# A change to a kernel

A Trainium2 kernel in raw Bass. Each change is traced through the code before it is run; then its result is given, and at the end why.

## The inputs

From the reference program:

~~~python
kernel_name = 'mk_vit_tower_cls_d1_tok_img1024_r4_1972a4'
~~~

The reference program's inputs, by name, type and shape:

~~~text
x: float32 [32, 64, 256, 4]
cls_tok: float32 [1, 1, 256]
L0_tok_Wq_w: float32 [64, 64]
L0_tok_Wq_b: float32 [64]
L0_tok_Wk_w: float32 [64, 64]
L0_tok_Wk_b: float32 [64]
L0_tok_Wv_w: float32 [64, 64]
L0_tok_Wv_b: float32 [64]
L0_tok_w_bias: float32 [256, 256]
L0_tok_out_w: float32 [256, 256]
L0_tok_out_b: float32 [256]
L0_tok_ln_g: float32 [256]
L0_tok_ln_b: float32 [256]
L0_tok_local_mask: bool [256, 256]
L0_attn_Wq: float32 [256, 256]
L0_attn_Wkv: float32 [256, 1280]
L0_attn_Wout: float32 [1024, 256]
L0_ffn_g1: float32 [256]
L0_ffn_Wq: float32 [256, 256]
L0_ffn_Wdkv: float32 [256, 128]
L0_ffn_Wuk: float32 [128, 256]
L0_ffn_Wuv: float32 [128, 256]
L0_ffn_Wo: float32 [256, 256]
L0_ffn_g2: float32 [256]
L0_ffn_gate_w: float32 [256, 8]
L0_ffn_w1: float32 [8, 256, 512]
L0_ffn_w2: float32 [8, 512, 256]
~~~

## The kernel

This version passes the check below. Parts that the changes do not touch are left out, as marked.

~~~python
from contextlib import ExitStack
import numpy as np
import concourse.bass as bass
from concourse import mybir
class Names:
    pass
F32 = mybir.dt.float32
F32R = mybir.dt.float32r
BF16 = mybir.dt.bfloat16
U8 = mybir.dt.uint8
I32 = mybir.dt.int32
U32 = mybir.dt.uint32
# ... lines 13 to 15 left out
P = 128
F, L, H = 64, 256, 4
MODEL = F * H
KT = MODEL // P
LT = L // P
SEQ = L + 1
# ... lines 22 to 26 left out
NEXP, HID = 8, 512
MT = HID // P
TOKT, TOKW = 5, 128
CHUNK = 66 * P
ROW = MODEL + 2
# ... lines 32 to 37 left out
def sbuf(nc, ctx, name, shape, dt=F32):
    return ctx.enter_context(nc.sbuf_tensor(name, shape, dt))
# ... lines 40 to 42 left out
def sems(nc, ctx, *names):
    held = [nc.alloc_semaphore(n) for n in names]
    ctx.callback(release, nc, held)
    return held
# ... lines 47 to 51 left out
def load_constants(nc, v, a):
    with ExitStack() as ctx:
# ... lines 54 to 80 left out
        ps = ctx.enter_context(nc.psum_tensor("ps0", [P, 8, 512], F32))
        (zeroed, tables, ld_bd, ld_w, ld_mask, ld_bias, ld_cls, ld_vcls, st_vcls, mask_f, wb_ready, wbT, bias_split,
         cls_stats, cls_norm, cls_T, cls_Tc, cls_proj, cls_sq, cls_ss, cls_rn, cls_unit, ld_qk, cls_mul, cls_sum,
         cls_pair, cls_step, cls_v, identr, cls_lift, cls_rstd, powers) = sems(
# ... lines 85 to 88 left out
        block = ctx.enter_context(nc.Block())
        @block.sync
        def _(sp):
# ... lines 92 to 108 left out
            for hh in range(2):
                rows = slice(hh * F, (hh + 1) * F)
                sp.dma_start(v.wkv_bd[rows, hh * F:(hh + 1) * F], a.wkT).then_inc(ld_bd, 16)
                sp.dma_start(v.wkv_bd[rows, P + hh * F:P + (hh + 1) * F], a.wvT).then_inc(ld_bd, 16)
                sp.dma_start(v.wq_bd[rows, hh * F:(hh + 1) * F], a.wqT).then_inc(ld_bd, 16)
# ... lines 114 to 136 left out
        def _(pool):
# ... lines 138 to 203 left out
        def _(act):
            act.wait_ge(wbT, 1)
            for s in range(LT):
                act.activation(v.ewT[:, s, :], ps[:, s, 0:L], ACT.Exp)
            act.wait_ge(cls_proj, 1)
            act.activation(sq[:, 0:512], ps[0:1, 3, :], ACT.Square).then_inc(cls_sq, 1)
            act.activation(sq[:, 512:1536], ps[0:1, 4:6, :].rearrange("p a n -> p (a n)"),
                           ACT.Square).then_inc(cls_sq, 1)
        @block.vector
        def _(dve):
# ... lines 214 to 218 left out
            dve.tensor_scalar(rstd[:, 1:2], mv[:, 1:2], LN_EPS, None, ALU.add).then_inc(cls_stats, 1)
# ... lines 220 to 250 left out
            dve.tensor_reduce(ss[:, 0:32], sq[:, 0:512].rearrange("p (g d) -> p g d", d=DK), AX.X,
                              ALU.add).then_inc(cls_ss, 1)
            dve.tensor_reduce(ss[:, 32:48], sq[:, 512:1536].rearrange("p (g d) -> p g d", d=DV), AX.X,
                              ALU.add).then_inc(cls_ss, 1)
# ... lines 255 to 271 left out
            dve.tensor_reduce(sums[:], qkw[:].rearrange("p w (h d) -> p w h d", d=DK), AX.X, ALU.add).then_inc(cls_sum, 1)
# ... lines 273 to 289 left out
            dve.tensor_reduce(pcr[:], pcm[:], AX.X, ALU.add).then_inc(cls_step, 1)
# ... lines 291 to 298 left out
        def _(pe):
            pe.wait_ge(tables, 1)
            pe.wait_ge(wb_ready, 1)
            for s in range(LT):
                for t in range(LT):
                    last = pe.transpose(ps[:, s, t * P:(t + 1) * P], wb[:, t, s * P:(s + 1) * P], v.ident[:])
            last.then_inc(wbT, 1)
            pe.wait_ge(cls_norm, 1)
            for k in range(KT):
                last = pe.transpose(ps[:, 2, k:k + 1], cn[:, k * P:(k + 1) * P], v.ident[0:1, 0:1])
            last.then_inc(cls_T, 1)
            pe.wait_ge(cls_Tc, 1)
            for k in range(KT):
                pe.matmul(ps[0:1, 3, :], cnT[:, k:k + 1], v.wqk[:, k, :], start=k == 0, stop=k == KT - 1)
            for n in range(2):
                for k in range(KT):
                    last = pe.matmul(ps[0:1, 4 + n, :], cnT[:, k:k + 1], v.wv[:, k, n * 512:(n + 1) * 512],
                                     start=k == 0, stop=k == KT - 1)
            last.then_inc(cls_proj, 1)
def mixer_and_attention(nc, v, a, nb):
    with ExitStack() as ctx:
# ... lines 320 to 373 left out
        ps = ctx.enter_context(nc.psum_tensor("psA", [P, 8, 512], F32))
        (x_loaded, x2_ready, q_done, kv_done, eq_done, ek_done, ev_done, den_done, den_t, den_r, num_done, y_done,
         hpre_done, ln_stats, ln_rooted, ln_done, h1_done, ln2_stats, ln2_rooted, xn_done, xn_T, xT_done) = sems(
# ... lines 377 to 379 left out
        (kT_done, kT_copied, k_sq, cls_done, prl_done, racl_done, k_lift, k_inv, v_done, v_sq, v_ss, v_lift, v_rn, v_c,
         v_ready, p_sq, p_hi, p_ready, acl_done, qT_done, qT_copied, q_sq, qn_done, q_lift, q_inv) = sems(
# ... lines 382 to 384 left out
        (sim_done, relu_done, prob_done, av_done, o_copied, o_sq, o_ss, ss_done, cleared) = sems(
            nc, ctx, "sim_done", "relu_done", "prob_done", "av_done", "o_copied", "o_sq", "o_ss", "ss_done", "cleared")
        (o_low, o_lift, o_rooted, o_norms, o_tanh, o_scale, sc_turned, sc_hi, sc_split, sc_spread, oT_done, out_done,
         h2_done, h2_stored, h1_kept, pool_step) = sems(
            nc, ctx, "o_low", "o_lift", "o_rooted", "o_norms", "o_tanh", "o_scale", "sc_turned", "sc_hi", "sc_split",
            "sc_spread", "oT_done", "out_done", "h2_done", "h2_stored", "h1_kept", "pool_step")
        block = ctx.enter_context(nc.Block())
# ... lines 392 to 394 left out
        VPIECES = ((0, 0, 4), (0, 1, 7), (1, 0, 5), (1, 1, 4))
# ... lines 396 to 407 left out
        def _(sp):
            def load_x(j):
                src = x_flat[bass.ds(j, 1)].rearrange("n c m -> c (n m)")
                sp.dma_start(xraw[0:F, 4:4 + L * H], src).then_inc(x_loaded, 16)
                sp.dma_start(xraw[F:P, 3:3 + L * H], src).then_inc(x_loaded, 16)
            def store(i):
                sp.wait_ge(h2_done, i + 1)
                sp.dma_start(a.hs[bass.ds(i, 1)].rearrange("n p m -> p (n m)"), h2[:]).then_inc(h2_stored, 16)
            load_x(0)
            sp.wait_ge(x2_ready, 1)
            load_x(1)
            with sp.Fori(2, nb) as j:
                at, done = sp.snap(j), sp.snap(j - 2)
                sp.wait_ge(x2_ready, j)
                load_x(at)
                store(done)
            store(nb - 2)
            store(nb - 1)
            sp.wait_ge(h2_stored, 16 * nb + 1)
        @block.gpsimd
        def _(pool):
# ... lines 429 to 433 left out
            def keep_h1(i, d):
                need(pool, h2_done, i)
                pool.wait_ge(h1_done, LT * i + LT)
                pool.sem_inc(pool_step, 1)
                pool.tensor_copy(h1k[:], h1[:, d]).then_inc(h1_kept, 1)
            def class_parts(j, e):
# ... lines 440 to 443 left out
                pool.sem_inc(pool_step, 1)
# ... lines 445 to 483 left out
        def _(act):
# ... lines 485 to 584 left out
        def _(dve):
            def layer_norm_stats(j, src, st, mvt, rs, sem):
# ... lines 587 to 593 left out
                dve.tensor_scalar(rs[:, 0], mvt[:, :, 1], LN_EPS, None, ALU.add).then_inc(sem, 1)
# ... lines 595 to 604 left out
            def denominators(j):
                dve.wait_ge(den_done, j + 1)
                dve.wait_ge(eq_done, j + 1)
                dve.scalar_tensor_tensor(den[:], eq[:], 1.0, ps[:, BDEN, :].rearrange("p (a n) -> p a n", a=2),
                                         ALU.add, ALU.mult).then_inc(den_t, 1)
                dve.wait_ge(den_t, j + 1)
                dve.reciprocal(rden[:], den[:]).then_inc(den_r, 1)
            def mixed_rows(j):
                dve.wait_ge(den_r, j + 1)
                dve.wait_ge(num_done, j + 1)
                dve.tensor_tensor(yT[:], ps[:, BNUM, :].rearrange("p (a n) -> p a n", a=2), rden[:],
                                  ALU.mult).then_inc(y_done, 1)
# ... lines 617 to 623 left out
            def first_norm(j, e):
# ... lines 625 to 627 left out
                for t in range(LT):
                    dve.scalar_tensor_tensor(h1[:, e, t], ln[:, t], rstd[:, 1, t:t + 1], v.b_ln[:], ALU.mult,
                                             ALU.add).then_inc(h1_done, 1)
# ... lines 631 to 644 left out
            def value_sums(j, n):
                t, half, _ = VPIECES[n]
                dve.wait_ge(v_sq, 4 * j + n + 1)
                dve.tensor_reduce(vss[:, t, 8 * half:8 * half + 8], vsq[:, n % 2].rearrange("p (g d) -> p g d", d=DV),
                                  AX.X, ALU.add).then_inc(v_ss, 1)
# ... lines 650 to 702 left out
            def result(i):
# ... lines 704 to 706 left out
                dve.tensor_tensor(h2[:], ps[:, BOUT, :], h1k[:].rearrange("p t n -> p (t n)"), ALU.add).then_inc(h2_done, 1)
# ... lines 708 to 792 left out
            dve.sem_inc(h2_stored, 1)
# ... lines 794 to 799 left out
        def _(pe):
# ... lines 801 to 837 left out
            def mixer_output(j):
                pe.wait_ge(y_done, j + 1)
# ... lines 840 to 897 left out
            def sim(i, d, p):
# ... lines 899 to 903 left out
                for t in range(LT):
                    for hh in range(2):
                        rows = slice(32 * (2 * g + hh), 32 * (2 * g + hh) + 32)
# ... lines 907 to 1050 left out
def class_tokens(nc, v, a, nb):
    NP = PAIRS * nb
    NT = NP // P
    with ExitStack() as ctx:
# ... lines 1055 to 1062 left out
        on = sbuf(nc, ctx, "b_on", [P, PAIRS, nb])
# ... lines 1064 to 1075 left out
        base = sbuf(nc, ctx, "b_base", [nb, MODEL])
        ps = ctx.enter_context(nc.psum_tensor("psB", [P, 8, 512], F32))
        (squared, norms_sum, norms, tanhed, scaled, unit, attn_out, h2_done, stat, y_done, ysq_done, rms, hn_done,
         hn_T, hT_done, c_done, cT_done, kv_done, v_copied, k_copied, vT_done, v_turned, spread, sc_turned,
         o_done, x_done, stored, lifted, rooted) = sems(
# ... lines 1081 to 1085 left out
        block = ctx.enter_context(nc.Block())
        oc = v.oclsT[:].rearrange("p a b -> p (a b)")
        @block.sync
        def _(sp):
            sp.wait_ge(v_copied, 1)
            sp.dma_start(a.vcls_mla[0:nb], vrow[:]).then_inc(stored, 16)
            sp.wait_ge(x_done, 2)
            rows = a.xs[0:nb * SEQ].rearrange("(n s) d -> n s d", s=SEQ)[:, 0, :]
            sp.dma_start(rows, x[:]).then_inc(stored, 16)
            rows = a.bs[0:nb * SEQ].rearrange("(n s) d -> n s d", s=SEQ)[:, 0, :]
            sp.dma_start(rows, base[:]).then_inc(stored, 16)
            sp.wait_ge(stored, 48)
        @block.gpsimd
        def _(pool):
            pool.wait_ge(lifted, 2)
            power(pool, nrm[:], ssum[:], v.root).then_inc(norms, 1)
            power(pool, rnm[:], ssm[:], v.inv_root).then_inc(norms, 1)
            pool.wait_ge(stat, 3)
            power(pool, rstd[:, 0:1], rstd[:, 4:5], v.inv_root).then_inc(rooted, 1)
            pool.wait_ge(rms, 2)
            power(pool, rstd[:, 3:4], rstd[:, 2:3], v.inv_root).then_inc(rooted, 1)
        @block.scalar
        def _(act):
            act.activation(sq[:], oc, ACT.Square).then_inc(squared, 1)
            act.wait_ge(norms, 1)
            act.activation(th[:], nrm[:], ACT.Tanh).then_inc(tanhed, 1)
            act.wait_ge(y_done, 1)
            act.activation(ysq[:], y[:], ACT.Square).then_inc(ysq_done, 1)
        @block.vector
        def _(dve):
# ... lines 1116 to 1126 left out
            dve.tensor_tensor(h2c[:], ps[0:nb, 1, 0:MODEL], v.cls32[0:nb, :], ALU.add).then_inc(h2_done, 1)
# ... lines 1128 to 1132 left out
            dve.tensor_scalar(rstd[:, 4:5], mv[:, 1:2], LN_EPS, None, ALU.add).then_inc(stat, 1)
            dve.wait_ge(rooted, 1)
            dve.tensor_scalar(y[:], h2c[:], mv[:, 0:1], rstd[:, 0:1], ALU.subtract, ALU.mult).then_inc(y_done, 1)
            dve.wait_ge(ysq_done, 1)
            dve.tensor_reduce(rstd[:, 1:2], ysq[:], AX.X, ALU.add).then_inc(rms, 1)
            dve.wait_ge(rms, 1)
            dve.tensor_scalar(rstd[:, 2:3], rstd[:, 1:2], 1.0 / MODEL, RMS_EPS, ALU.mult, ALU.add).then_inc(rms, 1)
# ... lines 1140 to 1148 left out
            dve.tensor_scalar(v.kclsT[:], ps[:, 6, 0:GROUPS * nb].rearrange("p (g n) -> p g n", g=GROUPS), v.onerow[:, 0:1],
                              None, ALU.add).then_inc(k_copied, 1)
# ... lines 1151 to 1157 left out
            dve.tensor_tensor(x[:], ps[0:nb, 7, 0:MODEL], y[:], ALU.add).then_inc(x_done, 1)
            dve.wait_ge(x_done, 1)
            dve.tensor_tensor(base[:], x[:], h2c[:], ALU.add).then_inc(x_done, 1)
        @block.tensor
        def _(pe):
# ... lines 1163 to 1197 left out
def latent_attention(nc, v, a, nb):
    with ExitStack() as ctx:
# ... lines 1200 to 1224 left out
        on = sbuf(nc, ctx, "m_on", [P, LT, MODEL])
        oT = sbuf(nc, ctx, "m_oT", [P, KT, L])
        x = sbuf(nc, ctx, "m_x", [P, LT, MODEL])
        base = sbuf(nc, ctx, "m_base", [P, LT, MODEL])
# ... lines 1229 to 1231 left out
        ps = ctx.enter_context(nc.psum_tensor("psC", [P, 8, 512], F32))
        (pad_done, preset, h2_loaded, vc_loaded, stored, ln_stats, rooted, y_done, kept, hn_done, hn_T, hT_done, lat_done,
         cT_done, k_done, k_copied, v_done, v_copied, q_done, q_copied, kcls_done, pool_step) = sems(
# ... lines 1235 to 1237 left out
        (s_done, max_done, nm_done, qx_done, t_done, c_done, exp_done, pc_done, pv_done, o_copied, back_done, rec_done,
         on_done, on_turned, oT_done, wo_done, x_done, base_done) = sems(
# ... lines 1240 to 1242 left out
        block = ctx.enter_context(nc.Block())
# ... lines 1244 to 1258 left out
        def _(sp):
            def load_h2(j, d, loaded):
                need(sp, h2_loaded, loaded)
                sp.dma_start(h2[:, d].rearrange("p t n -> p (t n)"),
                             a.hs[bass.ds(j, 1)].rearrange("n p m -> p (n m)")).then_inc(h2_loaded, 16)
# ... lines 1264 to 1268 left out
            def results(i, done):
                sp.wait_ge(x_done, done)
                sp.dma_start(xs_rows[bass.ds(i, 1)].rearrange("n (t p) d -> p (n t) d", p=P), x[:]).then_inc(stored, 16)
                sp.wait_ge(base_done, done)
                sp.dma_start(bs_rows[bass.ds(i, 1)].rearrange("n (t p) d -> p (n t) d", p=P),
                             base[:]).then_inc(stored, 16)
# ... lines 1275 to 1290 left out
            sp.dma_start(a.xs[nb * SEQ:nb * SEQ + pad].rearrange("(p r) d -> p (r d)", p=zparts), zrow[:]).then_inc(stored, 16)
            sp.dma_start(a.bs[nb * SEQ:nb * SEQ + pad].rearrange("(p r) d -> p (r d)", p=zparts), zrow[:]).then_inc(stored, 16)
# ... lines 1293 to 1299 left out
            sp.wait_ge(stored, 32 * nb + 32)
        @block.gpsimd
        def _(pool):
            def roots(j):
                pool.wait_ge(ln_stats, 8 * j + 8)
                power(pool, scale[:], below[:], v.inv_root).then_inc(rooted, 1)
            def keep(j, d):
                need(pool, base_done, j - 1)
                pool.wait_ge(y_done, LT * j + LT)
                pool.sem_inc(pool_step, 1)
                pool.tensor_tensor(hyk[:, d], h2[:, d], y[:], ALU.add).then_inc(kept, 1)
                pool.tensor_copy(yk[:, d], y[:]).then_inc(kept, 1)
            def sample(i, d, before, behind):
                if behind == 2:
                    roots(i + 2)
                if behind:
                    keep(i + 1, 1 - d)
            pool.memset(vc[:], 0.0).then_inc(preset, 1)
            pool.memset(V[:], 0.0).then_inc(preset, 1)
            pool.wait_ge(preset, 2)
            pool.affine_select(out=vc[:], in_=vc[:], compare_op=ALU.not_equal, fill=1.0, base=-DK,
                               pattern=[[0, 2], [0, GROUPS], [1, P]], channel_multiplier=-32).then_inc(preset, 1)
            pool.memset(V[:, :, :, :, DK:DK + 1], 1.0).then_inc(preset, 1)
            pool.memset(nm[:], 0.0).then_inc(preset, 1)
            pool.memset(zrow[:], 0.0).then_inc(pad_done, 1)
            roots(0)
            keep(0, 0)
            roots(1)
            samples(pool, sample, lambda i, d: None)
        @block.scalar
        def _(act):
# ... lines 1331 to 1401 left out
        def _(dve):
            def norm_stats(j, d):
# ... lines 1404 to 1411 left out
                dve.tensor_scalar(below[:, 0], mv[:, :, 1], LN_EPS, None, ALU.add).then_inc(ln_stats, 1)
# ... lines 1413 to 1417 left out
                dve.tensor_scalar(below[:, 1], share[:], RMS_EPS, None, ALU.add).then_inc(ln_stats, 1)
            def normalise(j, d):
                dve.wait_ge(rooted, j + 1)
                need(dve, kept, 2 * j)
                for t in range(LT):
                    dve.tensor_scalar(y[:, t], h2[:, d, t], mv[:, t, 0:1], scale[:, 0, t:t + 1], ALU.subtract,
                                      ALU.mult).then_inc(y_done, 1)
                need(dve, hn_T, j)
                dve.wait_ge(y_done, LT * j + LT)
# ... lines 1427 to 1429 left out
            def class_keys(j, d):
                dve.tensor_copy(kT[:, d, :, 0], v.kclsT[:, :, bass.ds(j, 1)].rearrange("p a b -> p (a b)")).then_inc(kcls_done, 1)
                dve.tensor_copy(kb[:, d], v.kblk[:, bass.ds(j, 1)].rearrange("p a g h -> p (a g) h")).then_inc(kcls_done, 1)
# ... lines 1433 to 1438 left out
            def lower_queries(i, d, g):
                dve.wait_ge(nm_done, 4 * i + g + 1)
                dve.tensor_tensor(qx[:, g % 2], ps[:, OB + g % 2, L:2 * L], qT[:, d, g], ALU.add).then_inc(qx_done, 1)
# ... lines 1442 to 1450 left out
            def result(i, d):
                dve.wait_ge(wo_done, i + 1)
                dve.wait_ge(stored, 32 * i + 32)
                dve.wait_ge(kept, 2 * i + 2)
                out = ps[:, BB, :].rearrange("p (t n) -> p t n", t=LT)
                dve.tensor_tensor(x[:], out, yk[:, d], ALU.add).then_inc(x_done, 1)
                dve.tensor_tensor(base[:], out, hyk[:, d], ALU.add).then_inc(base_done, 1)
# ... lines 1458 to 1492 left out
        def _(pe):
# ... lines 1494 to 1532 left out
            def scores(i, d, g):
# ... lines 1534 to 1544 left out
                for t in (1, 0):
                    cols, keys_t = (slice(0, SEQ), SEQ) if t else (slice(SEQ, SEQ + 1 + P), 1 + P)
                    for h in range(4):
                        rows = slice(32 * h, 32 * h + 32)
# ... lines 1549 to 1563 left out
            def lowered_scores(i, d, g):
                pe.wait_ge(qx_done, 4 * i + g + 1)
                for t in range(LT):
                    for h in range(4):
                        rows = slice(32 * h, 32 * h + 32)
# ... lines 1569 to 1679 left out
def load_experts(nc, v, a):
    with ExitStack() as ctx:
        NST = 4
        stage = sbuf(nc, ctx, "w_stage", [P, NST, KT * HID])
        w_loaded = sems(nc, ctx, *[f"w_loaded{n}" for n in range(NST)])
        hi_done, lo_done, g_loaded, misc = sems(nc, ctx, "w_hi", "w_lo", "g_loaded", "d_misc")
        block = ctx.enter_context(nc.Block())
        parts = [(v.w1h, v.w1l, e) for e in range(NEXP)] + [(v.w2h, v.w2l, e) for e in range(NEXP)]
        @block.sync
        def _(sp):
            sp.dma_start(v.g2[:], a.g2.partition_broadcast(P)).then_inc(g_loaded, 16)
            sp.dma_start(v.gate[:], a.gate_w.rearrange("(k p) e -> p k e", p=P)).then_inc(g_loaded, 16)
            for n, (h, _, e) in enumerate(parts):
                if n >= NST:
                    sp.wait_ge(lo_done, n - NST + 1)
                if h is v.w1h:
                    src = a.w1[e].rearrange("(k p) n -> p k n", p=P)
                    dst = stage[:, n % NST].rearrange("p (k n) -> p k n", k=KT)
                else:
                    src = a.w2[e].rearrange("(m p) d -> p m d", p=P)
                    dst = stage[:, n % NST].rearrange("p (m d) -> p m d", m=MT)
                sp.dma_start(dst, src).then_inc(w_loaded[n % NST], 16)
            sp.wait_ge(g_loaded, 32)
        @block.scalar
        def _(act):
            for n, (h, _, e) in enumerate(parts):
                act.wait_ge(w_loaded[n % NST], 16 * (n // NST + 1))
                act.activation(h[:, e], stage[:, n % NST], ACT.Copy).then_inc(hi_done, 1)
        @block.gpsimd
        def _(pool):
            pool.memset(v.inv_root_d[:], -0.5)
            pool.memset(v.zeros[:], 0.0).then_inc(misc, 1)
            pool.iota(v.token_no[:], pattern=[[P, v.groups * TOKT + 1]], base=0, channel_multiplier=1).then_inc(misc, 1)
            pool.memset(v.ones_d[:], 1.0)
            for e in range(NEXP):
                pool.memset(v.region[:, e:e + 1], float(e * v.rows_e))
            pool.iota(v.tile_no[:], pattern=[[1, v.tile_no.shape[1]]], base=0, channel_multiplier=0)
            pool.memset(v.lower[:], 1.0).then_inc(misc, 1)
            pool.memset(v.before[:], 1.0).then_inc(misc, 1)
# ... lines 1719 to 1727 stand in the diff
                               pattern=[[1, NEXP], [-1, NEXP]], channel_multiplier=0)
            pool.affine_select(out=v.before[:], in_=v.before[:], compare_op=ALU.is_gt, fill=0.0, base=0,
                               pattern=[[1, P]], channel_multiplier=-1)
            pool.affine_select(out=v.identd[:], in_=v.identd[:], compare_op=ALU.not_equal, fill=1.0, base=0,
                               pattern=[[-1, P]], channel_multiplier=1)
        @block.vector
        def _(dve):
            for n, (h, l, e) in enumerate(parts):
                dve.wait_ge(hi_done, n + 1)
                dve.tensor_tensor(l[:, e], stage[:, n % NST], h[:, e].bitcast(F32), ALU.subtract).then_inc(lo_done, 1)
def route(nc, v, a, groups):
    with ExitStack() as ctx:
# ... lines 1740 to 1742 left out
        tn = sbuf(nc, ctx, "d_tn", [P, 2, 2, TOKT, ROW])
# ... lines 1744 to 1752 left out
        second = sbuf(nc, ctx, "d_second", [P, TOKT, NEXP])
# ... lines 1754 to 1759 left out
        idx = sbuf(nc, ctx, "d_idx", [P, 2, 2, TOKT], U32)
        ps = ctx.enter_context(nc.psum_tensor("psR", [P, 8, 512], F32))
        x_loaded = sems(nc, ctx, "r_x0", "r_x1")
        (x_sq, rms, rooted, tn_done, t_T, tT_done, lg_done, lg_copied, ranked, chosen, eb_done, ex_done, counted,
         placed, slots, gates, step, idle_clear, rows_out) = sems(
            nc, ctx, "r_x_sq", "r_rms", "r_rooted", "r_tn", "r_t_T", "r_tT", "r_lg", "r_lg_copied", "r_ranked",
            "r_chosen", "r_eb", "r_ex", "r_counted", "r_placed", "r_slots", "r_gates", "r_step", "r_idle", "r_rows")
        block = ctx.enter_context(nc.Block())
        xs = a.xs[0:groups * TOKT * P].rearrange("(c t p) d -> c p t d", t=TOKT, p=P)
        @block.sync
        def _(sp):
            for n in range(v.idle_rows // P):
                r = NEXP * v.rows_e + n * P
                sp.dma_start(v.xg[r:r + P], v.zeros[:]).then_inc(idle_clear, 16)
            for g in range(groups):
                if g >= 2:
                    sp.wait_ge(tn_done, 2 * TOKT * (g - 1))
                    sp.wait_ge(x_sq, TOKT * (g - 1))
                sp.dma_start(x[:, g % 2], xs[g]).then_inc(x_loaded[g % 2], 16)
            sp.wait_ge(idle_clear, 16 * (v.idle_rows // P))
        @block.gpsimd
        def _(pool):
            def root(g):
                pool.wait_ge(rms, g + 1)
                power(pool, ms[:, g % 2, 2], ms[:, g % 2, 1], v.inv_root_d).then_inc(rooted, 1)
            root(0)
            root(1)
            for g in range(groups):
                pool.wait_ge(slots, g + 1)
                for t in range(TOKT):
                    for s in range(2):
                        sent = 2 * (TOKT * g + t) + s
                        if sent:
                            pool.wait_ge(rows_out, 16 * sent)
                        pool.indirect_dma_start(
                            v.xg, bass.IndirectOffsetOnAxis(ap=idx[:, g % 2, s, t:t + 1], axis=0),
                            tn[:, g % 2, s, t], None).then_inc(rows_out, 16)
                if g + 2 < groups:
                    root(g + 2)
            pool.wait_ge(rows_out, 32 * TOKT * groups)
        @block.scalar
        def _(act):
            def squares(g):
                act.wait_ge(x_loaded[g % 2], 16 * (g // 2 + 1))
                if g:
                    act.wait_ge(x_sq, TOKT * g)
                for t in range(TOKT):
                    act.activation(xsq[:, t], x[:, g % 2, t], ACT.Square,
                                   accum_out=ms[:, g % 2, 0, t:t + 1]).then_inc(x_sq, 1)
            squares(0)
            squares(1)
            for g in range(groups):
                act.wait_ge(t_T, g + 1)
                for n in range(3):
                    cols = min(512, TOKT * MODEL - 512 * n)
                    b = 3 * (g % 2) + n
                    act.activation(tT[:, b, 0:cols], ps[:, b, 0:cols], ACT.Copy).then_inc(tT_done, 1)
                act.wait_ge(lg_done, g + 1)
                if g >= 2:
                    act.wait_ge(ranked, g - 1)
                act.activation(lg[:, g % 2], ps[:, 6, 0:TOKT * NEXP].rearrange("p (t e) -> p t e", t=TOKT),
                               ACT.Copy).then_inc(lg_copied, 1)
                act.wait_ge(eb_done, g + 1)
                act.activation(ex[:, g % 2], eb[:, g % 2], ACT.Exp).then_inc(ex_done, 1)
                if g + 2 < groups:
                    act.wait_ge(rooted, g + 1)
                    squares(g + 2)
        @block.vector
        def _(dve):
            def mean_square(g):
                dve.wait_ge(x_sq, TOKT * g + TOKT)
                dve.tensor_scalar(ms[:, g % 2, 1], ms[:, g % 2, 0], 1.0 / MODEL, RMS_EPS, ALU.mult,
                                  ALU.add).then_inc(rms, 1)
            def rms_norm(g):
                dve.wait_ge(rooted, g + 1)
                if g >= 2:
                    dve.wait_ge(t_T, g - 1)
                    dve.wait_ge(rows_out, 32 * TOKT * (g - 1))
                for t in range(TOKT):
                    for s in range(2):
# ... lines 1840 to 1846 stand in the diff
            rms_norm(0)
            mean_square(1)
            for g in range(groups):
                s = STEPS * g
                dve.wait_ge(lg_copied, g + 1)
                one_e = lg[:, g % 2].unsqueeze(3).to_broadcast([P, TOKT, NEXP, NEXP])
                other = lg[:, g % 2].unsqueeze(2).to_broadcast([P, TOKT, NEXP, NEXP])
# ... lines 1854 to 1863 left out
                dve.tensor_tensor(gt[:], gt[:], eqm[:], ALU.add).then_inc(step, 1)
                dve.wait_ge(step, s + 5)
                dve.tensor_reduce(rank[:], gt[:], AX.X, ALU.add).then_inc(step, 1)
# ... lines 1867 to 1872 left out
                dve.tensor_tensor(second[:], exs[:], sab[:, 1], ALU.mult).then_inc(step, 1)
                dve.wait_ge(step, s + 9)
                dve.tensor_reduce(eb[:, g % 2], second[:], AX.X, ALU.add).then_inc(eb_done, 1)
                if g + 1 < groups:
# ... lines 1877 to 1879 left out
                dve.tensor_tensor(pos[:], ps[:, 7, 0:TOKT * NEXP].rearrange("p (t e) -> p t e", t=TOKT),
                                  v.fill[:, g % 2].unsqueeze(1).to_broadcast([P, TOKT, NEXP]),
                                  ALU.add).then_inc(step, 1)
                dve.tensor_tensor(v.fill[:, (g + 1) % 2], ps[:, 7, TOKT * NEXP:(TOKT + 1) * NEXP], v.fill[:, g % 2],
                                  ALU.add).then_inc(placed, 1)
# ... lines 1885 to 1888 left out
                dve.tensor_reduce(slot[:], posab[:], AX.X, ALU.add).then_inc(step, 1)
# ... lines 1890 to 1892 left out
                dve.tensor_scalar(es[:], ex[:, g % 2], 1.0, None, ALU.add).then_inc(step, 1)
                dve.wait_ge(step, s + 13)
                dve.reciprocal(tn[:, g % 2, 0, :, MODEL], es[:]).then_inc(gates, 1)
                dve.wait_ge(gates, 2 * g + 2)
                dve.tensor_tensor(tn[:, g % 2, 1, :, MODEL], ex[:, g % 2], tn[:, g % 2, 0, :, MODEL],
                                  ALU.mult).then_inc(slots, 1)
                if g + 2 < groups:
                    mean_square(g + 2)
        @block.tensor
        def _(pe):
            def turn(g):
# ... lines 1904 to 1906 left out
                for t in range(TOKT):
                    for k in range(KT):
                        c = (t % 2) * MODEL + k * P
                        last = pe.transpose(ps[:, 3 * (g % 2) + t // 2, c:c + P], tn[:, g % 2, 0, t, k * P:(k + 1) * P],
# ... lines 1911 to 1936 left out
def plan(nc, v):
    with ExitStack() as ctx:
        n_tab = v.tile_no.shape[1]
# ... lines 1940 to 1952 left out
        step, tails, cleared = sems(nc, ctx, "p_step", "p_tails", "p_cleared")
        block = ctx.enter_context(nc.Block())
        fill = v.fill[0:1, v.groups % 2]
        @block.sync
        def _(sp):
            sp.wait_ge(tails, 1)
            for ex in range(NEXP):
                r = sp.value_load(tail[0:1, ex:ex + 1], min_val=ex * v.rows_e, max_val=(ex + 1) * v.rows_e - P)
                sp.dma_start(v.xg[bass.ds(r, P)], v.zeros[:]).then_inc(cleared, 16)
            sp.wait_ge(cleared, 16 * NEXP)
        @block.vector
        def _(dve):
# ... lines 1965 to 1968 left out
            dve.tensor_scalar(up[:], n[:], float(P - 1), None, ALU.add).then_inc(step, 1)
# ... lines 1970 to 1976 left out
            dve.tensor_scalar(skip[:], tiles[:], -float(P), float(v.rows_e), ALU.mult, ALU.add).then_inc(step, 1)
            dve.wait_ge(step, 6)
            dve.tensor_reduce(ends[:], sums[:], AX.X, ALU.add).then_inc(step, 1)
# ... lines 1980 to 1985 left out
            dve.tensor_reduce(e[:], past[:], AX.X, ALU.add).then_inc(step, 1)
            dve.wait_ge(step, 10)
            dve.tensor_reduce(row[:], moved[:], AX.X, ALU.add).then_inc(step, 1)
            dve.wait_ge(step, 11)
            dve.tensor_scalar(v.tile_e[:], e[:], float(NEXP - 1), None, ALU.min).then_inc(step, 1)
            dve.wait_ge(step, 12)
            dve.scalar_tensor_tensor(v.tile_row[:], b[:], float(P), row[:], ALU.mult, ALU.add).then_inc(step, 1)
def experts(nc, v, out):
    with ExitStack() as ctx:
        XD = 4
        x = sbuf(nc, ctx, "e_x", [P, XD, ROW])
        meta = sbuf(nc, ctx, "e_meta", [P, XD, 2])
        xh = sbuf(nc, ctx, "e_xh", [P, 2, KT, P], F32R)
        xl = sbuf(nc, ctx, "e_xl", [P, 2, KT, P], F32R)
# ... lines 2000 to 2012 stand in the diff
        HB, SB, XB, YB = 0, 2, 4, 6
        @block.sync
        def _(sp):
            def load(b, d):
                row = sp.value_load(v.tile_row[0:1, bass.ds(b, 1)], min_val=0, max_val=top)
                sp.dma_start(x[:, d], v.xg[bass.ds(row, P)]).then_inc(x_loaded[d], 16)
            for b in range(XD + 3):
                if b >= XD:
                    sp.wait_ge(x_lo, b - XD + 1)
                load(b, b % XD)
            with sp.Fori(0, (n_tiles - 1) // XD) as i:
                for d in range(XD):
                    sp.wait_ge(x_lo, XD * i + d + 4)
                    load(sp.snap(XD * i + d + XD + 3), (d + 3) % XD)
            n_loads = n_tiles - 1 + XD + 3
            for d in range(XD):
# ... lines 2029 to 2047 stand in the diff
                act.wait_ge(x_T, n)
                act.activation(xh[:, d].rearrange("p k n -> p (k n)"), ps[:, XB + d, 0:MODEL],
                               ACT.Copy).then_inc(x_hi, 1)
            def silu(d, n):
                act.wait_ge(hid_done, n)
                act.activation(S[:, d], ps[:, HB + d, :], ACT.Silu).then_inc(silu_done, 1)
            def s_high(d, n):
                act.wait_ge(s_T, n)
                act.activation(sh[:, d].rearrange("p k n -> p (k n)"), ps[:, SB + d, :], ACT.Copy).then_inc(s_hi, 1)
            x_high(0, 1)
            x_high(1, 2)
            silu(0, 1)
            s_high(0, 1)
            x_high(0, 3)
            with act.Fori(0, (n_tiles - 1) // 2) as i:
                for d in range(2):
                    silu(1 - d, 2 * i + d + 2)
                    s_high(1 - d, 2 * i + d + 2)
                    x_high(1 - d, 2 * i + d + 4)
        @block.vector
        def _(dve):
            def x_low(b, n):
                d = b % 2
                dve.wait_ge(x_hi, n)
                dve.tensor_copy(meta[:, b % XD], x[:, b % XD, MODEL:ROW])
                dve.tensor_tensor(xl[:, d].rearrange("p k n -> p (k n)"), ps[:, XB + d, 0:MODEL],
                                  xh[:, d].rearrange("p k n -> p (k n)").bitcast(F32), ALU.subtract).then_inc(x_lo, 1)
            def s_low(d, n):
                dve.wait_ge(s_hi, n)
# ... lines 2077 to 2087 stand in the diff
            s_low(0, 1)
            x_low(2, 3)
            with dve.Fori(0, (n_tiles - 1) // XD) as i:
                for d in range(XD):
                    take(d, XD * i + d + 1)
                    s_low((d + 1) % 2, XD * i + d + 2)
                    x_low(d + 3, XD * i + d + 4)
            take(n_tiles - 1, n_tiles)
        @block.tensor
        def _(pe):
            now = [pe.alloc_register(f"expert_now{n}") for n in range(XD)]
            ahead = [pe.alloc_register(f"expert_next{n}") for n in range(XD)]
            def read_experts(regs, at):
                pe.load(regs, v.tile_e[0:1, bass.ds(at, XD)])
            def part(w, e, c, n):
                return w[:, bass.ds(e, 1), c:c + n].rearrange("p a n -> p (a n)")
            def turn_x(b):
                for k in range(KT):
                    last = pe.transpose(ps[:, XB + b % 2, k * P:(k + 1) * P], x[:, b % XD, k * P:(k + 1) * P],
                                        v.identd[:])
                last.then_inc(x_T, 1)
            def hidden(d, e):
# ... lines 2110 to 2115 left out
                last.then_inc(hid_done, 1)
            def turn_s(d):
                for m in range(MT):
                    last = pe.transpose(ps[:, SB + d, m * P:(m + 1) * P], S[:, d, m * P:(m + 1) * P], v.identd[:])
                last.then_inc(s_T, 1)
            def output(d, e, lows):
                pe.wait_ge(s_hi, lows)
                for m in range(MT):
                    c = m * MODEL
                    pe.matmul(ps[:, YB + d, 0:MODEL], sh[:, d, m], part(v.w2h, e, c, MODEL), start=m == 0, stop=False)
                    pe.matmul(ps[:, YB + d, 0:MODEL], sh[:, d, m], part(v.w2l, e, c, MODEL), start=False, stop=False)
                pe.wait_ge(s_lo, lows)
                for m in range(MT):
                    last = pe.matmul(ps[:, YB + d, 0:MODEL], sl[:, d, m], part(v.w2h, e, m * MODEL, MODEL),
                                     start=False, stop=m == MT - 1)
                last.then_inc(w2_done, 1)
# ... lines 2132 to 2137 left out
            pe.wait_ge(x_lo, 1)
            hidden(0, known(now[0]))
            pe.wait_ge(silu_done, 1)
# ... lines 2141 to 2143 left out
            with pe.Fori(0, (n_tiles - 1) // XD) as i:
                es = [known(r) for r in now]
                for d in range(XD):
                    pe.wait_ge(x_lo, XD * i + d + 2)
                    if d == XD - 1:
                        es.append(known(ahead[0]))
                    hidden((d + 1) % 2, es[d + 1])
                    if d == XD - 2:
                        read_experts(ahead, pe.snap(XD * i + XD))
                    output(d % 2, es[d], XD * i + d + 1)
                    pe.wait_ge(silu_done, XD * i + d + 2)
                    turn_s((d + 1) % 2)
                    pe.wait_ge(x_loaded[(d + 3) % XD], 16 * i + (16 if d == 0 else 32))
                    turn_x(d + 3)
# ... lines 2158 to 2163 stand in the diff
    v = Names()
    with ExitStack() as ctx:
        v.cls_row = sbuf(nc, ctx, "cls_row", [1, MODEL])
        v.cls32 = sbuf(nc, ctx, "cls32", [32, MODEL])
        v.wqk = sbuf(nc, ctx, "wqk", [P, KT, 512])
        v.wv = sbuf(nc, ctx, "wv", [P, KT, 1024])
        v.wkv_bd = sbuf(nc, ctx, "wkv_bd", [P, 2 * P])
# ... lines 2171 to 2206 left out
        mixer_and_attention(nc, v, a, nb)
        class_tokens(nc, v, a, nb)
        latent_attention(nc, v, a, nb)
    v.groups = nb * SEQ // (TOKT * P) + 1
    tokens = v.groups * TOKT * P
    v.rows_e = tokens + P
# ... lines 2213 to 2218 stand in the diff
        v.lower = sbuf(nc, ctx, "lower", [P, NEXP, NEXP])
        v.upto = sbuf(nc, ctx, "upto", [P, NEXP, NEXP])
        v.before = sbuf(nc, ctx, "before", [P, P], BF16)
# ... lines 2222 to 2228 stand in the diff
        v.tile_e = sbuf(nc, ctx, "tile_e", [1, n_tab], I32)
        v.tile_row = sbuf(nc, ctx, "tile_row", [1, n_tab], I32)
        v.inv_root_d = sbuf(nc, ctx, "inv_root_d", [P, 1])
        v.g2 = sbuf(nc, ctx, "g2b", [P, MODEL])
        v.gate = sbuf(nc, ctx, "gate", [P, KT, NEXP])
        v.w1h, v.w1l, v.w2h, v.w2l = [sbuf(nc, ctx, n, [P, NEXP, KT * HID], F32R)
                                      for n in ("w1h", "w1l", "w2h", "w2l")]
        load_experts(nc, v, a)
# ... lines 2237 to 2242 stand in the diff
    g = {n: np.asarray(x) for n, x in inputs.items()}
    wkv = g["L0_attn_Wkv"].reshape(MODEL, HEADS, DK + DV)
    wk, wv = wkv[:, :, :DK].reshape(MODEL, HEADS * DK), wkv[:, :, DK:].reshape(MODEL, HEADS * DV)
    arrays = {
        "x": g["x"], "cls_tok": g["cls_tok"].reshape(1, MODEL),
        "wqT": g["L0_tok_Wq_w"].T, "wkT": g["L0_tok_Wk_w"].T, "wvT": g["L0_tok_Wv_w"].T,
# ... lines 2249 to 2253 left out
        "wqk": np.concatenate([g["L0_attn_Wq"], wk], axis=1), "wv": wv, "wout": g["L0_attn_Wout"],
        "g1": g["L0_ffn_g1"].reshape(1, MODEL), "ffn_wq": g["L0_ffn_Wq"], "wdkv": g["L0_ffn_Wdkv"],
        "wukv": np.concatenate([g["L0_ffn_Wuk"], g["L0_ffn_Wuv"]], axis=1), "wo": g["L0_ffn_Wo"],
# ... lines 2257 to 2259 left out
    nb = g["x"].shape[0]
    rows = -(-nb * SEQ // CHUNK) * CHUNK
    nc = bacc.Bacc("TRN2", target_bir_lowering=False, num_devices=1)
    args, launched = {}, {}
    for name, x in arrays.items():
        x = np.ascontiguousarray(x)
        launched["in_" + name] = x
        args[name] = nc.dram_tensor("in_" + name, x.shape, mybir.dt.from_np(x.dtype), kind="ExternalInput").ap()
# ... lines 2268 to 2294 left out
    a.xs = nc.dram_tensor("xs", (rows, MODEL), F32, kind="Internal").ap()
    a.bs = nc.dram_tensor("bs", (rows, MODEL), F32, kind="Internal").ap()
    a.hs = nc.dram_tensor("hs", (nb, P, LT * MODEL), F32, kind="Internal").ap()
    a.vcls_attn = nc.dram_tensor("vcls_attn", (1, HEADS * DV), F32, kind="Internal").ap()
    a.vcls_mla = nc.dram_tensor("vcls_mla", (nb, MODEL), F32, kind="Internal").ap()
    out = nc.dram_tensor("out_rows", (rows, MODEL), F32, kind="ExternalOutput").ap()
# ... lines 2301 to 2303 left out
~~~

## The check

Each version is built for the chip and then run in the instruction-level simulator with its race detector on. The run must end, and the outputs must be finite and agree with the reference within bounds. A version can fail by a data race, a semaphore race, a deadlock, NaN or inf, wrong values, a read of memory that it has not written, or a refusal by the build. The simulator fills memory that was never written with NaN and refuses most reads of bytes that still belong to an earlier tile.

## Change 1, to the kernel above

~~~diff
--- before.py
+++ after.py
@@ -1719,9 +1719,10 @@
             pool.memset(v.upto[:], 1.0).then_inc(misc, 1)
             pool.memset(v.identd[:], 0.0).then_inc(misc, 1)
             pool.wait_ge(misc, 6)
-            pool.tensor_copy(v.token[:], v.token_no[:]).then_inc(misc, 1)
-            pool.wait_ge(misc, 7)
-            pool.tensor_copy(v.zeros[:, MODEL + 1:MODEL + 2], v.token[:, v.groups * TOKT:v.groups * TOKT + 1])
+            for s in range(2):
+                pool.tensor_scalar(v.token[:, s], v.token_no[:], float(s * v.rows), None, ALU.add).then_inc(misc, 1)
+            pool.wait_ge(misc, 8)
+            pool.tensor_copy(v.zeros[:, MODEL + 1:MODEL + 2], v.token[:, 0, v.groups * TOKT:v.groups * TOKT + 1])
             pool.affine_select(out=v.lower[:], in_=v.lower[:], compare_op=ALU.is_gt, fill=0.0, base=0,
                                pattern=[[1, NEXP], [-1, NEXP]], channel_multiplier=0)
             pool.affine_select(out=v.upto[:], in_=v.upto[:], compare_op=ALU.is_ge, fill=0.0, base=0,
@@ -1840,7 +1841,7 @@
                         dve.scalar_tensor_tensor(tn[:, g % 2, s, t, 0:MODEL], x[:, g % 2, t], ms[:, g % 2, 2, t:t + 1],
                                                  v.g2[:], ALU.mult, ALU.mult).then_inc(tn_done, 1)
                 for s in range(2):
-                    dve.tensor_copy(tn[:, g % 2, s, :, MODEL + 1], v.token[:, g * TOKT:(g + 1) * TOKT])
+                    dve.tensor_copy(tn[:, g % 2, s, :, MODEL + 1], v.token[:, s, g * TOKT:(g + 1) * TOKT])
             STEPS = 13
             dve.tensor_copy(v.fill[:, 0], v.region[:]).then_inc(placed, 1)
             mean_square(0)
@@ -2000,13 +2001,13 @@
         S = sbuf(nc, ctx, "e_S", [P, 2, HID])
         sh = sbuf(nc, ctx, "e_sh", [P, 2, MT, P], F32R)
         sl = sbuf(nc, ctx, "e_sl", [P, 2, MT, P], F32R)
-        y = sbuf(nc, ctx, "e_y", [P, 2, MODEL])
-        dest = sbuf(nc, ctx, "e_dest", [P, 2], U32)
+        y = sbuf(nc, ctx, "e_y", [P, XD, MODEL])
+        dest = sbuf(nc, ctx, "e_dest", [P, XD], U32)
         ps = ctx.enter_context(nc.psum_tensor("psE", [P, 8, 512], F32))
         x_loaded = sems(nc, ctx, *[f"e_x{d}" for d in range(XD)])
-        x_T, x_hi, x_lo, hid_done, silu_done, s_T, s_hi, s_lo, w2_done, y_done, y_free, added = sems(
+        x_T, x_hi, x_lo, hid_done, silu_done, s_T, s_hi, s_lo, w2_done, y_done, y_free, put = sems(
             nc, ctx, "e_x_T", "e_x_hi", "e_x_lo", "e_hid", "e_silu", "e_s_T", "e_s_hi", "e_s_lo", "e_w2", "e_y",
-            "e_y_free", "e_added")
+            "e_y_free", "e_put")
         block = ctx.enter_context(nc.Block())
         n_tiles = v.n_tiles
         top = v.xg.shape[0] - P
@@ -2029,19 +2030,22 @@
                 sp.wait_ge(x_loaded[d], 16 * ((n_loads + XD - 1 - d) // XD))
         @block.gpsimd
         def _(pool):
-            def add_rows(d):
-                pool.indirect_dma_start(out, bass.IndirectOffsetOnAxis(ap=dest[:, d:d + 1], axis=0), y[:, d], None,
-                                        compute_op=ALU.add).then_inc(added, 16)
-            pool.sem_inc(y_free, 2)
-            pool.wait_ge(y_done, 1)
-            add_rows(0)
-            with pool.Fori(0, (n_tiles - 1) // 2) as i:
-                for d in range(2):
-                    pool.wait_ge(y_done, 2 * i + d + 2)
-                    pool.wait_ge(added, 32 * i + 16 * d + 16)
+            def put_rows(b, n):
+                pool.wait_ge(y_done, n + 1)
+                if b:
+                    pool.wait_ge(put, 16 * n)
                     pool.sem_inc(y_free, 1)
-                    add_rows(1 - d)
-            pool.wait_ge(added, 16 * n_tiles)
+                pool.indirect_dma_start(v.planes, bass.IndirectOffsetOnAxis(ap=dest[:, b % XD:b % XD + 1], axis=0),
+                                        y[:, b % XD], None).then_inc(put, 16)
+            pool.sem_inc(y_free, XD)
+            turns = (n_tiles - 1) // XD
+            put_rows(0, 0)
+            with pool.Fori(0, turns) as i:
+                for d in range(XD):
+                    put_rows(d + 1, XD * i + d + 1)
+            for b in range(turns * XD + 1, n_tiles):
+                put_rows(b, b)
+            pool.wait_ge(put, 16 * n_tiles)
         @block.scalar
         def _(act):
             def x_high(d, n):
@@ -2077,11 +2081,11 @@
                 dve.tensor_tensor(sl[:, d].rearrange("p k n -> p (k n)"), ps[:, SB + d, :],
                                   sh[:, d].rearrange("p k n -> p (k n)").bitcast(F32), ALU.subtract).then_inc(s_lo, 1)
             def take(b, n):
-                d = b % 2
+                d, r = b % 2, b % XD
                 dve.wait_ge(w2_done, n)
                 dve.wait_ge(y_free, n)
-                dve.tensor_copy(dest[:, d:d + 1], meta[:, b % XD, 1:2])
-                dve.tensor_scalar(y[:, d], ps[:, YB + d, 0:MODEL], meta[:, b % XD, 0:1], None,
+                dve.tensor_copy(dest[:, r:r + 1], meta[:, b % XD, 1:2])
+                dve.tensor_scalar(y[:, r], ps[:, YB + d, 0:MODEL], meta[:, b % XD, 0:1], None,
                                   ALU.mult).then_inc(y_done, 1)
             x_low(0, 1)
             x_low(1, 2)
@@ -2158,6 +2162,51 @@
                 for have, new in zip(now, ahead):
                     pe.reg_mov(have, new)
             output((n_tiles - 1) % 2, known(now[0]), n_tiles)
+def merge(nc, v, out):
+    with ExitStack() as ctx:
+        ND = 3
+        base = sbuf(nc, ctx, "f_base", [P, ND, TOKT, MODEL])
+        first = sbuf(nc, ctx, "f_first", [P, ND, TOKT, MODEL])
+        second = sbuf(nc, ctx, "f_second", [P, ND, TOKT, MODEL])
+        loaded = sems(nc, ctx, *[f"f_in{n}" for n in range(ND)])
+        stored = sems(nc, ctx, *[f"f_st{n}" for n in range(ND)])
+        pair_head, pair_rest, summed = sems(nc, ctx, "f_pair_head", "f_pair_rest", "f_sum")
+        block = ctx.enter_context(nc.Block())
+        size = v.groups * TOKT * P
+        mine = out[0:size].rearrange("(c t p) d -> c p t d", t=TOKT, p=P)
+        firsts = v.planes[0:size].rearrange("(c t p) d -> c p t d", t=TOKT, p=P)
+        seconds = v.planes[v.rows:v.rows + size].rearrange("(c t p) d -> c p t d", t=TOKT, p=P)
+        @block.sync
+        def _(sp):
+            for g in range(v.groups):
+                if g >= ND:
+                    sp.wait_ge(stored[g % ND], 16 * (g // ND))
+                sp.dma_start(base[:, g % ND], mine[g]).then_inc(loaded[g % ND], 16)
+                sp.dma_start(first[:, g % ND], firsts[g]).then_inc(loaded[g % ND], 16)
+                sp.dma_start(second[:, g % ND], seconds[g]).then_inc(loaded[g % ND], 16)
+        @block.gpsimd
+        def _(pool):
+            for g in range(v.groups):
+                pool.wait_ge(loaded[g % ND], 48 * (g // ND + 1))
+                pool.tensor_tensor(first[:, g % ND, 0:2], first[:, g % ND, 0:2], second[:, g % ND, 0:2],
+                                   ALU.add).then_inc(pair_head, 1)
+        @block.vector
+        def _(dve):
+            for g in range(v.groups):
+                d = g % ND
+                dve.wait_ge(loaded[d], 48 * (g // ND + 1))
+                dve.tensor_tensor(first[:, d, 2:TOKT], first[:, d, 2:TOKT], second[:, d, 2:TOKT],
+                                  ALU.add).then_inc(pair_rest, 1)
+                dve.wait_ge(pair_head, g + 1)
+                dve.wait_ge(pair_rest, g + 1)
+                dve.tensor_tensor(base[:, d], base[:, d], first[:, d], ALU.add).then_inc(summed, 1)
+        @block.scalar
+        def _(act):
+            for g in range(v.groups):
+                act.wait_ge(summed, g + 1)
+                act.dma_start(mine[g], base[:, g % ND]).then_inc(stored[g % ND], 16)
+            for n in range(ND):
+                act.wait_ge(stored[n], 16 * ((v.groups + ND - 1 - n) // ND))
 def build(nc, a, out):
     nb = a.x.shape[0]
     a.bs = out
@@ -2213,6 +2262,8 @@
     v.n_tiles = 2 * tokens // P + NEXP - 1
     n_tab = v.n_tiles - 1 + 8
     v.idle_rows = (n_tab - 2 * tokens // P) * P
+    v.rows = a.xs.shape[0]
+    v.planes = nc.dram_tensor("planes", (2 * v.rows, MODEL), F32, kind="Internal").ap()
     v.xg = nc.dram_tensor("xg", (NEXP * v.rows_e + v.idle_rows, ROW), F32, kind="Internal").ap()
     with ExitStack() as ctx:
         v.identd = sbuf(nc, ctx, "identd", [P, P])
@@ -2222,7 +2273,7 @@
         v.ones_d = sbuf(nc, ctx, "ones_d", [P, P], BF16)
         v.zeros = sbuf(nc, ctx, "zeros", [P, ROW])
         v.token_no = sbuf(nc, ctx, "token_no", [P, v.groups * TOKT + 1], I32)
-        v.token = sbuf(nc, ctx, "token", [P, v.groups * TOKT + 1])
+        v.token = sbuf(nc, ctx, "token", [P, 2, v.groups * TOKT + 1])
         v.region = sbuf(nc, ctx, "region", [P, NEXP])
         v.fill = sbuf(nc, ctx, "fill", [P, 2, NEXP])
         v.tile_no = sbuf(nc, ctx, "tile_no", [1, n_tab], I32)
@@ -2237,6 +2288,7 @@
         route(nc, v, a, v.groups)
         plan(nc, v)
         experts(nc, v, out)
+    merge(nc, v, out)
 def kernel(**inputs):
     import concourse.bacc as bacc
     from concourse.bass_utils import run_bass_kernel_spmd as run
~~~

### Trace

1. Hunks in order.
 - `load_experts`: `v.token` gets two planes, written by two `pool.tensor_scalar` adding `s * v.rows`. The wait on `misc` goes from 7 to 8, and the `zeros` column reads `v.token[:, 0, ...]`.
 - `route`: copies `v.token[:, s, ...]` into column MODEL+1 of `tn`.
 - `experts`: `y` and `dest` get XD=4 slots and `added` becomes `put`. The Pool block becomes `put_rows`, a plain scatter into `v.planes`. `take` uses slot `r = b % XD`.
 - New `merge`: 3-slot buffers `base`, `first`, `second`; semaphores `loaded[3]`, `stored[3]`, `pair_head`, `pair_rest`, `summed`.
 - `build`: adds `v.rows`, DRAM `v.planes` and the wider `token`, and calls `merge` after the weights' context.

2. Sizes. `v.cls32` is `[32, MODEL]` and is sliced `[0:nb, :]` against nb rows, so nb is at most 32. With nb=32: nb*SEQ=8224, rows=8448, groups=8224//640+1=13, tokens=8320, n_tiles=130+7=137, MODEL=256. `v.rows` is set before the `with` in which `load_experts` reads it.

3. `misc`. Increments ahead of the first wait: zeros, the token_no iota, lower, before, upto, identd, which makes 6. The two `tensor_scalar` calls make 8, and the wait asks for 8, so both planes are complete before the zeros column is copied. Every `misc` increment is on Pool and the semaphore is local to this function. Operands are int32 `[P,66]` in, fp32 `[P,66]` out and an fp32 immediate, all SBUF, with no PSUM for GpSimd. The largest value is about 16.9 thousand, exact in fp32.

4. Do dump rows stay in bounds? Column 65 of plane 0 is 8320+p, at most 8447, below 8448. In `planes` (16896 rows) this neither enters `[0:8320]` nor reaches plane 1, which starts at 8448. Plane 1 indices run 8448..16767. All are in bounds and none overlap.

5. Is every row that `merge` reads written? Each of the 8320 tokens, padding included, is sent twice by `for s in range(2)` with row `tn[:, g % 2, s, t]`, whose last column now carries the plane's index. One expert row per (token, s) therefore gives one write per plane row. The tiles of `n_tiles` cover all filled rows, which the accumulating form also needed for its sums. Padding rows come from `v.zeros` with 128 distinct dump indices, so no index repeats inside a scatter; across scatters they are serialised (step 6).

6. Pool loop. `put_rows(0,0)` waits `y_done>=1` and issues. In the loop, i=0, d=0 has n=1: it waits `y_done>=2` and `put>=16`, increments `y_free`, issues slot 1. A middle trip, i=17, d=2, has n=71, slot 3, wait `put>=1136`. The last, i=33, d=3, has n=136, b=4, slot 0, wait `put>=2176`. turns=34, and `range(137, 137)` is empty. The final wait is 16*137=2192. Only one scatter is in flight, so each `put` threshold has a single meaning, as the Trainium skill requires of DMA semaphores: only the full count says all data landed.

7. Could `take` overwrite a slot being read? Tile t waits `y_free>=t+1`. Pool starts at 4. Tile 4 needs 5, which comes in `put_rows(1,1)` after `put>=16`, that is, after tile 0's scatter. In general the increment to t+1 follows the landing of tiles 0..t-4, and t-4 is the last user of slot t%4. `take(d, XD * i + d + 1)` uses r=d for tile 4i+d; the last call has b=136, r=0, matching Pool's slot 0. `dest` is written on the Vector engine just before the `y` write carrying `y_done`, whose queue is strict FIFO.

8. Is there a deadlock? DVE waits on a scatter four tiles back. That scatter waits only for its own `y_done` and the preceding `put`. The changed waits point at the same tile or an earlier one, so they form no cycle.

9. Does easier running of `take` upset PSUM bank YB? PE reuses YB+d for tile t after `x_lo>=t+2`. `x_low` with n=t+2 follows `take` of tile t-2 in DVE's loop. That ordering rests on `x_lo`, not on `y_free`, and stands.

10. `16*n` with n=`XD*i+d+1` multiplies a compound loop expression. `roots(i + 2)` feeding `8 * j + 8` does the same kind of thing if its i is a register; `samples` is left out, so that is not certain. Ordinary expression lowering is the only reliance.

11. `merge` loads. g=0,1,2 load freely. g=3 waits `stored[0]>=16`; g=12 waits `stored[0]>=64`. A slot gets three loads of 16, and consumers wait for 48, 96, up to 240 for g=12. The next trio on a slot cannot start before the store, so a partial count cannot satisfy the wait.

12. Could a load overwrite `first`/`second` while Pool still reads them? Pool's read increments `pair_head`; DVE waits `pair_head>=g+1` before the sum, then `summed`, then Activation's store, then `stored`, then SP. The chain covers both readers.

13. Pool writes `first[:, d, 0:2]` and DVE writes `first[:, d, 2:5]`: bytes 0..2047 and 2048..5119 per partition, disjoint. The full read waits for both semaphores, including DVE's own `pair_rest`, which the skill's warning about DRAIN not securing a same-engine read-after-write calls for. Their SBUF port conflict costs only time.

14. DRAM. `mine[g]` is loaded, then stored after `summed` of that g; groups are disjoint row ranges. `planes` is complete because Pool waits for `put` 2192 before the experts block ends. `out` was filled in earlier phases, whose SP streams wait for `stored`. Final waits: (13+2)//3=5, 14//3=4, 13//3=4, the store counts per slot.

15. Space. `merge` takes 9*5*256*4=46080 B, outside the weights' context. Experts grow by about 2 KiB beside 131072 B of weights, `token` by 264 B. Far from the limit.

16. Values. The result is base + (first + second), each product scaled by its own gate; only fp32 rounding order changes. Nothing found fails. The riskiest access is `merge` reading `v.planes`, where an unwritten row would give NaN; the copy `v.token[:, s, g * TOKT:(g + 1) * TOKT]`, together with the wait `put, 16 * n_tiles`, closes it. A pass is expected.

Verdict before the run: it passes the check (chance of passing: 90 in 100).

### Result

The version passed the check. It also gave the right result on a Trainium2 chip.

## Why change 1 passed

A near version failed with a semaphore race:

~~~text
SemaphoreRace: Pool (I-9190) increments semaphore 106:f_pair from 3 to 4 and is not ordered after DVE (I-9218)'s wait for it >= 2, which can be met by DVE (I-9216) (incremented it to 1) and also by this update: on hardware the wait may pass after either.
~~~

From that version to this one:

~~~diff
--- before.py
+++ after.py
@@ -2171,5 +2171,5 @@
         loaded = sems(nc, ctx, *[f"f_in{n}" for n in range(ND)])
         stored = sems(nc, ctx, *[f"f_st{n}" for n in range(ND)])
-        paired, summed = sems(nc, ctx, "f_pair", "f_sum")
+        pair_head, pair_rest, summed = sems(nc, ctx, "f_pair_head", "f_pair_rest", "f_sum")
         block = ctx.enter_context(nc.Block())
         size = v.groups * TOKT * P
@@ -2190,5 +2190,5 @@
                 pool.wait_ge(loaded[g % ND], 48 * (g // ND + 1))
                 pool.tensor_tensor(first[:, g % ND, 0:2], first[:, g % ND, 0:2], second[:, g % ND, 0:2],
-                                   ALU.add).then_inc(paired, 1)
+                                   ALU.add).then_inc(pair_head, 1)
         @block.vector
         def _(dve):
@@ -2197,6 +2197,7 @@
                 dve.wait_ge(loaded[d], 48 * (g // ND + 1))
                 dve.tensor_tensor(first[:, d, 2:TOKT], first[:, d, 2:TOKT], second[:, d, 2:TOKT],
-                                  ALU.add).then_inc(paired, 1)
-                dve.wait_ge(paired, 2 * g + 2)
+                                  ALU.add).then_inc(pair_rest, 1)
+                dve.wait_ge(pair_head, g + 1)
+                dve.wait_ge(pair_rest, g + 1)
                 dve.tensor_tensor(base[:, d], base[:, d], first[:, d], ALU.add).then_inc(summed, 1)
         @block.scalar
~~~

It holds most narrowly in `merge`. There Pool adds `first[:, d, 0:2]`, DVE adds `first[:, d, 2:TOKT]`, and DVE then reads the whole `first[:, d]`.

Pool waits only on `loaded`. With three slots it can finish groups 0, 1 and 2 before DVE's first sum, because group 3's loads must wait for group 0's store. In the near version both engines raised `f_pair`, and DVE waited for `2 * g + 2`. For group 0, two Pool increments alone reach 2 while DVE's own half is unfinished. The message says so: DVE's I-9216 raised the count to 1, Pool's I-9190 raised it from 3 to 4, and I-9218's wait for 2 may be met by either. I-9190 is likely Pool's add for group 1: two DVE increments plus two Pool increments.

Now `pair_head` is raised by Pool alone and `pair_rest` by DVE alone. `pool.tensor_tensor` for group g is the increment that brings `pair_head` to `g + 1`, however far Pool runs ahead. `dve.wait_ge(pair_rest, g + 1)` covers DVE's own write. The Trainium skill requires that second wait: the DVE drain does not make a same-engine read-after-write safe. The rule of the semaphore race comes from the message.

The trace in hindsight. Steps 12 and 13 decided it: both waits, `pair_head` and `pair_rest`, precede the full read. They did not ask what Pool's lead over DVE would do to a shared count, which is what the near version shows.

Step 9 is false for the last tile: "PE reuses YB+d for tile t after `x_lo>=t+2`" would need 138 for tile 136, but the last such wait is for 137 (4*33+3+2). The order there comes from `s_lo`: `output` of tile 135 waits for 136, which DVE raises after taking tile 134.

Step 5 rested on left-out lines (the index and slot arithmetic) and step 10 on a guess about lowering; the pass settles both for these inputs, the chip run included.

To carry over. Where a change splits one buffer's work between two engines and a third instruction reads it all, check whether one engine, running ahead, can meet a summed count on a shared semaphore; give each producer its own.
